# A change to a kernel

A Trainium2 kernel in raw Bass. Each change is traced through the code before it is run; then its result is given, and at the end why.

## The inputs

From the reference program:

~~~python
kernel_name = 'mk_adaln_d4_jaxref_r8_15a42c'
~~~

The reference program's inputs, by name, type and shape:

~~~text
L0_attn_x: float32 [16, 256, 256]
L0_attn_log_decay: float32 [16]
L0_attn_Wq: float32 [256, 256]
L0_attn_Wk: float32 [256, 256]
L0_attn_Wv: float32 [256, 256]
L0_attn_Wo: float32 [256, 256]
L0_attn_Wg1: float32 [256, 16]
L0_attn_Wg2: float32 [16, 256]
L0_attn_norm_w: float32 [256]
L0_ffn_lut: float32 [16]
L0_ffn_gate_idx: int32 [688, 256]
L0_ffn_up_idx: int32 [688, 256]
L0_ffn_down_idx: int32 [256, 688]
L0_c: float32 [16, 256]
L0_wmod: float32 [256, 1536]
L1_attn_Wq: float32 [256, 256]
L1_attn_Wk: float32 [256, 256]
L1_attn_Wv: float32 [256, 256]
L1_attn_Wo: float32 [256, 256]
L1_attn_lq1: float32 [8]
L1_attn_lk1: float32 [8]
L1_attn_lq2: float32 [8]
L1_attn_lk2: float32 [8]
L1_ffn_gate_w: float32 [8, 256]
L1_ffn_expert_w: float32 [8, 256, 256]
L1_ffn_expert_b: float32 [8, 256]
L1_c: float32 [16, 256]
L1_wmod: float32 [256, 1536]
L2_attn_B: float32 [128, 256]
L2_attn_C: float32 [256, 128]
L2_attn_D: float32 [256]
L2_ffn_weight: float32 [256, 256]
L2_ffn_lora_A: float32 [8, 16, 256]
L2_ffn_lora_B: float32 [8, 256, 16]
L2_ffn_router_w: float32 [8, 256]
L2_c: float32 [16, 256]
L2_wmod: float32 [256, 1536]
L3_attn_w_qkv: float32 [256, 768]
L3_attn_w_out: float32 [256, 256]
L3_attn_decay_param: float32 [16]
L3_ffn_select_weight: float32 [8, 256, 8]
L3_ffn_select_mean_diff: float32 [8, 256]
L3_ffn_imp_center: float32 [8]
L3_ffn_imp_slope: float32 [8]
L3_ffn_lora_update: float32 [8, 256, 8]
L3_ffn_lora_degen: float32 [8, 256, 8]
L3_ffn_bias_w: float32 [8, 256]
L3_ffn_debias_w: float32 [8, 256]
L3_c: float32 [16, 256]
L3_wmod: float32 [256, 1536]
~~~

## The kernel

This version passes the check below. Parts that the changes do not touch are left out, as marked.

~~~python
import math
from contextlib import ExitStack
import numpy as np
import concourse.bass as bass
from concourse import mybir
F32 = mybir.dt.float32
F32R = mybir.dt.float32r
BF16 = mybir.dt.bfloat16
I32 = mybir.dt.int32
ALU = mybir.AluOpType
ACT = mybir.ActivationFunctionType
AX = mybir.AxisListType
P = 128
B = 16
T = 256
TT = T // P
D = 256
KH = D // P
LAYERS = 4
SECTIONS = 6
LN_EPS = 1e-5
HEADS = 16
HD = D // HEADS
# ... lines 24 to 31 left out
NS = 64
LORA_SCALE = 2.0
PHASES = ["L0_attn", "L0_ffn", "L1_attn", "L1_ffn", "L2_attn", "L2_ffn", "L3_attn", "L3_ffn"]
# ... lines 35 to 52 left out
        self.sem, self.base, self.per = sem, base, per
# ... lines 54 to 60 left out
class Signals:
    def __init__(self, sig):
        self.stat_raw, self.stat, self.rstd_raw, self.rstd, self.xn = \
            sig("stat_raw"), sig("stat"), sig("rstd_raw"), sig("rstd"), sig("xn")
        self.xT, self.h, self.hfree, self.y, self.x = \
            sig("xT"), sig("h"), sig("hfree"), sig("y"), sig("x")
        self.acc, self.acc0, self.att, self.ax = \
            sig("acc"), sig("acc0"), sig("att"), sig("ax")
        self.bias_ps, self.clip, self.den_ps, self.e, self.ed = \
# ... lines 70 to 84 stand in the diff
        self.parts, self.pick, self.picked, self.prob, self.pv = \
            sig("parts"), sig("pick"), sig("picked"), sig("prob"), sig("pv")
        self.q, self.q_ps, self.qs, self.rden = sig("q"), sig("q_ps"), sig("qs"), sig("rden")
        self.rl, self.rn, self.rn_raw, self.rt, self.scan = \
            sig("rl"), sig("rn"), sig("rn_raw"), sig("rt"), sig("scan")
        self.score, self.se_ps, self.split, self.sq, self.state = \
            sig("score"), sig("se_ps"), sig("split"), sig("sq"), sig("state")
        self.state_ps, self.sumk, self.tk, self.u, self.unit_ps = \
            sig("state_ps"), sig("sumk"), sig("tk"), sig("u"), sig("unit_ps")
        self.v, self.v_ps, self.wx, self.wx_ps, self.y1 = \
            sig("v"), sig("v_ps"), sig("wx"), sig("wx_ps"), sig("y1")
        self.kv = sig("kv")
        self.wide, self.wide_ps = sig("wide"), sig("wide_ps")
        self.h_hi, self.h_lo, self.hid_hi, self.hid_lo = sig("h_hi"), sig("h_lo"), sig("hid_hi"), sig("hid_lo")
        self.y_ps, self.z, self.zT_ps, self.zr, self.zz = \
            sig("y_ps"), sig("z"), sig("zT_ps"), sig("zr"), sig("zz")
def slots(eng, slot, first, steady, last):
    lo, hi = steady
    assert lo % 2 == 0 and hi % 2 == 0 and hi > lo
    for i in range(first, lo):
# ... lines 105 to 110 left out
def layout(**inputs):
# ... lines 112 to 114 left out
    two = lambda w: np.ascontiguousarray(w.reshape(KH, P, -1).transpose(1, 0, 2))
    out = {"x": a["L0_attn_x"].reshape(B, TT, P, D)}
    out["c"] = np.ascontiguousarray(np.stack([two(a[f"L{i}_c"].T) for i in range(LAYERS)], 1))
    out["wmod"] = np.stack([a[f"L{i}_wmod"] for i in range(LAYERS)])
    ident = np.eye(P, dtype=f)
    out["ident"] = ident
# ... lines 121 to 150 left out
    out["ident_b"] = ident.astype(bf)
# ... lines 152 to 159 left out
    rows = lambda w: w.transpose(1, 0, 2).reshape(D, NS)
    out["l3_sw"] = two(rows(a["L3_ffn_select_weight"]))
    out["l3_up"] = two(np.concatenate([rows(a["L3_ffn_lora_update"]), np.zeros((D, E), f)], 1))
# ... lines 163 to 173 left out
def build(nc, ins, y_out, first=0, last=8):
    ctx = ExitStack()
    with ctx:
        def sem(name):
            return ctx.enter_context(nc.semaphore(name))
        taken = {}
        def sb(name, shape, dt=F32, stack=ctx):
            taken[stack] = taken.get(stack, 0) + math.prod(shape[1:]) * (2 if dt == BF16 else 4)
            return stack.enter_context(nc.sbuf_tensor(name, shape, dt))
        common = ["stat_raw", "stat", "rstd_raw", "rstd", "xn", "xT", "h", "hfree", "y", "x"]
        per_phase = {
            "L0_attn": {"q_ps": 1, "k_ps": 1, "v_ps": 1, "q": 1, "k": 1, "v": 1, "kg": 1,
                        "gate_ps": 1, "gate": 1, "score": 16, "prob": 16, "pv": 2, "oT": 1,
                        "otok_ps": 1, "u": 1, "sq": 1, "ms": 1, "rn_raw": 1, "rn": 1, "og": 1, "ogT_ps": 1, "ogT": 1,
                        "y_ps": 1, "bits": 1, "leaf": 1, "tree": 3, "pick": 1, "picked": 1},
            "L0_ffn": {"gate_ps": FT - 1, "gate": FT, "hid": FT, "hid_hi": FT, "hid_lo": FT, "h_hi": 1, "h_lo": 1, "y_ps": 1},
            "L1_ffn": {"logit_ps": 1, "lcopy": 1, "rt": 16, "ed": 1, "e": 1, "g": 1, "gT_ps": 1, "gT": 1,
                       "bias_ps": 1, "acc0": 1, "unit_ps": 7, "acc": 16, "h_hi": 1, "h_lo": 1},
            "L2_ffn": {"logit_ps": 1, "lcopy": 1, "rt": 16, "ed": 1, "e": 1, "g": 1, "gT_ps": 1, "gT": 1,
                       "wx_ps": 1, "wx": 1, "ax": 1, "y_ps": 1},
            "L1_attn": {"q_ps": 1, "k_ps": 1, "q": 1, "k": 1, "v": 1, "split": 4, "parts": 2, "max_ps": 24, "max": 24,
                        "msplit": 6, "mparts": 2, "mT_ps": 2, "mT": 2, "score": 24, "prob": 24, "pv": 4, "oT": 4,
                        "otok_ps": 4, "rl": 4, "u": 4, "att": 1, "sq": 1, "ms": 1, "rn_raw": 1, "rn": 1, "og": 1,
                        "ogT_ps": 1, "ogT": 1, "y_ps": 1},
# ... lines 198 to 204 stand in the diff
        names = common + sorted({n for d in per_phase.values() for n in d})
        sems = {n: sem(n) for n in names}
        ga_in = [sem("ga_in0"), sem("ga_in1")]
        base = {n: 0 for n in names}
        sigs = []
        for p in range(first, last):
# ... lines 211 to 216 left out
            return ga_in[b.par], v if b.reg is None else b.reg * 8 + v
        x_in = [sem("x_in_first"), sem("x_in_rest")]
        const_in = sem("const_in")
        idx_in = sem("idx_in")
        wmod_in = [sem(f"wmod_in{i}") for i in range(LAYERS)]
        table_in = sem("table_in")
# ... lines 223 to 229 stand in the diff
        scT = sb("scT", [P, LAYERS, KH, B])
        modT = sb("modT", [P, 2 * LAYERS, 2, KH, B])
        hT = [sb(f"hT{i}", [P, KH, T]) for i in range(2)]
        xn = [sb(f"xn{i}", [P, TT, D]) for i in range(2)]
        st6 = [sb(f"st6_{i}", [P, TT, 6]) for i in range(2)]
        mv = [sb(f"mv{i}", [P, TT, 2]) for i in range(2)]
# ... lines 236 to 251 left out
        ga_dram = nc.dram_tensor("ga_dram", (2 * LAYERS, B, D), F32, kind="Internal").ap()
        PS = ctx.enter_context(nc.psum_tensor("PS", [P, 8, 512], F32))
# ... lines 254 to 257 left out
        wbuf = lambda n, shape, k=2, dt=F32: [sb(f"{n}{i}", shape, dt, work) for i in range(k)]
# ... lines 259 to 265 left out
        l1_acc = wbuf("l1_acc", [P, TT, D])
# ... lines 267 to 271 left out
        l2_ax = wbuf("l2_ax", [P, T])
# ... lines 273 to 286 left out
        l3_mx, l3_ht, l3_oms = wbuf("l3_mx", [NS + E, T]), wbuf("l3_ht", [P, TT, D]), wbuf("l3_oms", [P, TT])
        l3_n, l3_z, l3_zz = sb("l3_n", [E, T], F32, work), sb("l3_z", [E, T], F32, work), sb("l3_zz", [NS + E, T], F32, work)
        l3_ez, l3_ee, l3_y1 = sb("l3_ez", [P, TT, E], F32, work), sb("l3_ee", [P, TT, E], F32, work), sb("l3_y1", [P, TT, D], F32, work)
        work.close()
        lut_lo = sb("lut_lo", [P, 2 * KH * INTER + FT * D])
        l2_dd_set = sem("l2_dd_set")
        ffn_size = max(taken[w] for w in taken if w is not ctx)
        beyond = ffn_size - 4 * (2 * KH * INTER + FT * D)
# ... lines 295 to 300 stand in the diff
        l2_b = sb("l2_b", [P, KH, P], F32, work)
        l2_c = sb("l2_c", [P, D], F32, work)
        l2_d = sb("l2_d", [P, KH], F32, work)
        l2_dd = sb("l2_dd", [P, KH, P], F32, work)
        l2_st = [sb(f"l2_st{i}", [P, T], F32, work) for i in range(2)]
        work.close()
        work = ExitStack()
# ... lines 308 to 311 left out
        u_sb, sq_sb, og_sb, ogT_sb = (sb("l0_" + n, [P, TT, D], F32, work) for n in ("u", "sq", "og", "ogT"))
        oT = sb("l0_oT", [P, KH, T], F32, work)
        ms_sb = sb("l0_ms", [P, TT * HEADS], F32, work)
        prob_a, prob_b = wbuf("l0_prob_a", [P, 4, 2, T]), wbuf("l0_prob_b", [P, 4, 2, P])
# ... lines 316 to 327 left out
        qT, kT = wbuf("l0_qT", [P, KH, 2, T]), wbuf("l0_kT", [P, KH, T])
        vpad = wbuf("l0_vpad", [P, TT, HEADS // 2, 4, HD])
        g1T = wbuf("l0_g1T", [HD, T])
        gate = wbuf("l0_gate", [P, TT, D])
# ... lines 332 to 342 left out
        l1_vpad, mparts = wbuf("l1_vpad", [P, TT, HEADS, 32]), wbuf("mparts", [P, TT, P], 2, BF16)
        qk32, qk_rest = sb("qk32", [P, 2, KH * T], F32, work), sb("qk_rest", [P, 2, KH * T], F32, work)
        early_h = taken[work]
        qk_parts = wbuf("qk_parts", [P, 3, 2, KH * T], 2, BF16)
        negmax = wbuf("negmax", [P, TT, 32])
        m_rest = sb("m_rest", [P, TT, 16], F32, work)
        maxT = wbuf("maxT", [48, T], 2, BF16)
        pw = [[wbuf(f"pw{i}_{pr}_", [P, 2, T]) for pr in range(2)] for i in range(2)]
        pz = [wbuf(f"pz{i}_", [P, 4, P]) for i in range(2)]
# ... lines 352 to 357 left out
        before = l0a_size + 512 - 4 * (6 * T + 4 * FT * T + 4 * KH * T)
        work = ExitStack()
        sb("before", [P, before // 4], F32, work)
        act_sb, hid = wbuf("l0f_act", [P, T], 3), wbuf("l0f_hid", [P, T], 3)
        hid_parts = wbuf("l0f_hid_parts", [P, 2, FT, T])
        l0_h_parts = wbuf("l0_h_parts", [P, 2, KH, T])
# ... lines 364 to 369 left out
        h_parts = wbuf("h_parts", [P, 2, KH, T])
# ... lines 371 to 377 left out
        l3_r, l3_e = wbuf("l3_r", [P, KH * T]), wbuf("l3_e", [P, KH * T])
        l3_qk = wbuf("l3_qk", [P, KH, T])
        l3_sk, l3_kv, l3_skv, l3_qs = (sb("l3_" + n, [P, KH, T], F32, work) for n in ("sk", "kv", "skv", "qs"))
        l3_num = wbuf("l3_num", [P, KH, T])
# ... lines 382 to 425 left out
        def ln_transpose(pe, pl, s, b):
# ... lines 427 to 429 left out
            for kh in range(KH):
                for t in range(TT):
                    last_ = pe.transpose(PS[:, 0, kh * T + t * P:kh * T + (t + 1) * P],
                                         xn[b.par][:, t, kh * P:(kh + 1) * P], ident[:, :])
            last_.then_inc(s.xT.sem, 1)
        def modulate(act, pl, s, b):
            sub = first + pl
# ... lines 437 to 439 left out
            for kh in range(KH):
                last_ = act.activation(hT[b.par][:, kh, :], PS[:, 0, kh * T:(kh + 1) * T], ACT.Identity,
                                       bias=modT[:, sub, 0, kh, bass.ds(b.n, 1)],
                                       scale=modT[:, sub, 1, kh, bass.ds(b.n, 1)])
            last_.then_inc(s.h.sem, 1)
        def gate_load(sp, pl, s, b):
            if has(pl, b - 2):
                sp.wait_ge(*s.y(b - 2))
            sp.dma_start(ga_sb[b.par][:, :], ga_dram[first + pl, bass.ds(b.n, 1), :].rearrange("a d -> (a d)")
# ... lines 449 to 458 left out
        def psum_free(pe, pl):
            if pl > 0:
                pe.wait_ge(*sigs[pl - 1].y(Idx(None, B - 1)))
            elif first > 0:
                mod_done(pe)
        def memory_free(eng, pl):
            if pl > 0:
                if first + pl == 1:
                    eng.wait_ge(*sigs[pl - 1].x(Idx(None, B - 1)))
            elif first > 0:
                mod_done(eng)
        def mod_done(eng):
            eng.wait_ge(ga_scr, 16 * LAYERS)
            eng.wait_ge(mod_sems["col"], LAYERS)
        begun = {}
        depth = lambda step, pl: (2 if step in (ln_stats, ln_rstd) else 1) + (1 if first + pl == 2 else 0)
# ... lines 475 to 482 left out
        def further(step, eng, pl, b):
            assert begun.get((step, pl), 0) == b
            step(eng, pl, sigs[pl], Idx(None, b))
            begun[step, pl] = b + 1
        M = mod_sems
        def early(step, eng):
            if first == 0:
                step(eng, 0, sigs[0], Idx(None, 0))
                begun[step, 0] = 1
# ... lines 492 to 523 stand in the diff
                g = PS[0:B, 1 + i, :].rearrange("p (s d) -> p s d", s=2)
                size, twice = y_sb[0][0:B], y_sb[1][0:B]
                if i:
                    dve.wait_ge(M["ga"], i)
                dve.tensor_scalar(twice, g, 0.0, 2.0, ALU.is_ge, ALU.mult).then_inc(M["both"], 1)
                dve.tensor_scalar(size, g, -1.0, None, ALU.mult).then_inc(M["sign"], 1)
                dve.wait_ge(M["sign"], i + 1)
                dve.tensor_tensor(size, size, g, ALU.max).then_inc(M["clip"], 1)
                dve.wait_ge(M["clip"], 2 * i + 1)
                dve.tensor_scalar(size, size, 0.25, None, ALU.max).then_inc(M["clip"], 1)
                dve.wait_ge(M["clip"], 2 * i + 2)
                dve.wait_ge(M["both"], i + 1)
                dve.scalar_tensor_tensor(g_out[i][:, :, :], twice, -1.0, size, ALU.add, ALU.mult).then_inc(M["ga"], 1)
                dve.wait_ge(M["col_ps"], i + 1)
                cols = PS[:, 5 + i % 3, 0:8 * B].rearrange("p (s c k) -> p s c k", s=2, c=2)
                to = modT[:, 2 * i:2 * i + 2, :, :, :].rearrange("p s c k b -> p s c (k b)")
                dve.tensor_copy(to[:, :, 0, :], cols[:, :, 0, :])
                dve.tensor_scalar(to[:, :, 1, :], cols[:, :, 1, :], 1.0, None, ALU.add).then_inc(M["col"], 1)
                if i == 0:
                    early(ln_stats, dve)
                    early(ln_apply, dve)
                    if first == 0:
                        dve.wait_ge(setup["exp"], 1)
                        dve.tensor_tensor(l0_decay[:, :, :], l0_decay[:, :, :],
                                          causal[:, :].unsqueeze(1).broadcast_to([P, HEADS, T]), ALU.mult).then_inc(setup["decay"], 1)
        def mod_sync(sp):
            for i in range(LAYERS):
                sp.wait_ge(M["ga"], i + 1)
                sp.dma_start(ga_dram[2 * i:2 * i + 2].rearrange("s b d -> b s d"), g_out[i][:, :, :]).then_inc(ga_scr, 16)
            sp.wait_ge(ga_scr, 16 * LAYERS)
        LOOP0 = (4, 14)
        def bank(i, rows=P):
            return PS[0:rows, i, :]
        JOBS = [(m, r, first_) for m in range(KH) for first_ in (True, False) for r in range(4)]
        N_JOBS = len(JOBS)
# ... lines 559 to 565 stand in the diff
                        last_ = pe.matmul(bank(bk)[:, m * T:(m + 1) * T], l0_w[n][:, kh, m * P:(m + 1) * P],
                                          hT[b.par][:, kh, :], start=kh == 0, stop=kh == 1)
                last_.then_inc(done.sem, 1)
            def project_q(b):
                pe.wait_ge(*s.h(b))
                if (b - 1).ok:
# ... lines 572 to 577 stand in the diff
                if (b - 2).ok:
                    pe.wait_ge(*s.u(b - 2))
                elif (b - 1).ok:
                    pe.wait_ge(*s.kg(b - 1))
                project_T(b, "k", 2, s.k_ps)
            def project_v(b):
                pe.wait_ge(*s.q(b))
# ... lines 585 to 589 left out
            def project_g1(b):
                pe.wait_ge(*s.k(b))
                for kh in range(KH):
                    last_ = pe.matmul(PS[0:HD, 2, 0:T], l0_wg1[:, kh, :], hT[b.par][:, kh, :], start=kh == 0, stop=kh == 1)
                last_.then_inc(s.hfree.sem, 1)
            def project_gate(b):
# ... lines 596 to 600 left out
                last_.then_inc(s.gate_ps.sem, 1)
            def scores(b, jobs):
                for j in jobs:
# ... lines 604 to 611 left out
                    rows_ = slice(32 * r, 32 * r + 32)
# ... lines 613 to 619 left out
            def values(b, m):
                pe.wait_ge(*s.prob(b, 8 * m + 8))
                if m == 0:
                    pe.wait_ge(*s.v(b))
                    if (b - 1).ok:
                        pe.wait_ge(*s.oT(b - 1))
                for kt in range(TT):
                    for side in range(2):
                        for r in range(4):
                            o = PS[32 * r:32 * r + 32, 7, m * T + kt * P:(m + 1) * T]
# ... lines 630 to 633 left out
            def by_token(b, i):
                pe.wait_ge(*s.oT(b))
# ... lines 636 to 639 left out
                for t in range(TT):
                    for m in range(KH):
                        last_ = pe.transpose(bank(2)[:, t * D + m * P:t * D + (m + 1) * P], oT[:, m, t * P:(t + 1) * P], ident[:, :])
                last_.then_inc(s.otok_ps.sem, 1)
            def normed_T(b, i):
                pe.wait_ge(*s.og(b))
                if i.ok:
                    pe.wait_ge(*s.kg(i))
                for kh in range(KH):
                    for t in range(TT):
                        last_ = pe.transpose(bank(2)[:, kh * T + t * P:kh * T + (t + 1) * P],
                                             og_sb[:, t, kh * P:(kh + 1) * P], ident[:, :])
# ... lines 652 to 659 left out
            def slot(i):
# ... lines 661 to 680 left out
                ahead(ln_transpose, pe, pl, i, 1)
# ... lines 682 to 695 left out
        def l0a_scalar(act, pl, s):
            memory_free(act, pl)
            act.wait_ge(setup["lut_step"], 1)
            act.wait_ge(M["col"], LAYERS)
# ... lines 700 to 707 left out
            def slot(i):
# ... lines 709 to 719 left out
                if i.ok:
# ... lines 721 to 728 left out
                    if d.ok:
                        act.wait_ge(*s.gate_ps(d))
                    act.activation(g1T[i.par][:, :], PS[0:HD, 2, 0:T], ACT.Copy).then_inc(s.kg.sem, 1)
                ahead(modulate, act, pl, i, 1)
                if d.ok:
# ... lines 734 to 736 left out
                    act.activation(ogT_sb[:, :, :].rearrange("p k t -> p (k t)"), bank(2), ACT.Copy).then_inc(s.ogT.sem, 1)
                if c.ok:
# ... lines 739 to 741 left out
                    act.activation(oT[:, :, :].rearrange("p m t -> p (m t)"), bank(7), ACT.Copy).then_inc(s.oT.sem, 1)
                if i.ok:
                    act.wait_ge(*s.gate_ps(i))
                    if d.ok:
                        act.wait_ge(*s.u(d))
                    act.activation(gate[i.par][:, :, :].rearrange("p t d -> p (t d)"), bank(1), ACT.Tanh, scale=0.5)\
                       .then_inc(s.gate.sem, 1)
# ... lines 749 to 753 left out
        def l0a_vector(dve, pl, s):
# ... lines 755 to 768 left out
            def choose(b, level):
# ... lines 770 to 775 left out
                both = l0_tree[:, :, :].rearrange("p (j a k) n -> p j a k n", a=2, k=1 << level - 1)
                dve.copy_predicated(both[:, :, 0, 0, :], l0_bits[:, level, :].unsqueeze(1).broadcast_to([P, n, SLICE]),
                                    both[:, :, 1, 0, :]).then_inc(s.tree.sem, 1)
            def chosen_hi(b):
                dve.wait_ge(*s.tree(b, 3))
                if not (b - 1).ok:
                    dve.wait_ge(M["ga"], LAYERS)
# ... lines 783 to 796 left out
            def slot(i):
                c, d = i - 1, i - 2
                if d.ok:
                    dve.wait_ge(*s.otok_ps(d))
                    dve.wait_ge(*s.gate(d))
                    if (d - 1).ok:
                        dve.wait_ge(*s.sq(d - 1))
                        dve.wait_ge(*s.og(d - 1))
                    dve.scalar_tensor_tensor(u_sb[:, :, :].rearrange("p t d -> p (t d)"),
                                             gate[d.par][:, :, :].rearrange("p t d -> p (t d)"), 1.0, bank(2),
# ... lines 807 to 820 left out
                if i.reg is None and i.off == 0:
                    dve.wait_ge(setup["decay"], 1)
                    dve.wait_ge(ga_scr, 16 * LAYERS)
# ... lines 824 to 831 left out
            def mean_square(b):
                dve.wait_ge(*s.sq(b))
                if (b - 1).ok:
                    dve.wait_ge(*s.og(b - 1))
# ... lines 836 to 840 left out
        def l0a_pool(pool, pl, s):
# ... lines 842 to 846 left out
            def group_norm(b):
# ... lines 848 to 854 left out
                pool.tensor_tensor(og_sb[:, :, :].rearrange("p t (h e) -> p (t h) e", e=HD),
                                   u_sb[:, :, :].rearrange("p t (h e) -> p (t h) e", e=HD),
                                   ms_sb[:, :].unsqueeze(2).broadcast_to([P, TT * HEADS, HD]), ALU.mult).then_inc(s.og.sem, 1)
            def slot(i):
# ... lines 859 to 862 left out
                if d.ok:
                    pool.wait_ge(*s.u(d))
                    pool.tensor_tensor(sq_sb[:, :, :], u_sb[:, :, :], u_sb[:, :, :], ALU.mult).then_inc(s.sq.sem, 1)
# ... lines 866 to 880 left out
        def l0f_tensor(pe, pl, s):
            psum_free(pe, pl)
            pe.wait_ge(*sigs[pl - 1].picked(Idx(None, B - 1)))
            def slot(i):
                if i.ok:
                    pe.wait_ge(*s.h_lo(i))
                    for m in range(FT):
                        r = rows_of(m)
                        if m >= 3:
                            pe.wait_ge(*s.hid(i, m - 2))
                        elif (i - 1).ok:
                            pe.wait_ge(*s.hid(i - 1, m + 4))
                        for n, w in enumerate((gate_w, up_w)):
                            for kh in range(KH):
                                last_ = matmul3(pe, PS[0:r, 1 + m % 3, n * T:(n + 1) * T], [x[:, kh, m * P:m * P + r] for x in w],
# ... lines 896 to 898 left out
                        else:
                            last_.then_inc(s.gate_ps.sem, 1)
                        if m == (1 if i.reg is None and i.off == B - 1 else 2):
                            ahead(ln_transpose, pe, pl, i, 1)
# ... lines 903 to 905 left out
                else:
                    ahead(ln_transpose, pe, pl, i, 1)
# ... lines 908 to 920 left out
        def l0f_wait_gu(eng, s, b, m):
            if m == FT - 1:
                eng.wait_ge(*s.hfree(b))
            else:
                eng.wait_ge(*s.gate_ps(b, m + 1))
        def l0f_scalar(act, pl, s):
            memory_free(act, pl)
            def slot(i):
                if i.ok:
                    for m in range(FT):
                        r = rows_of(m)
                        l0f_wait_gu(act, s, i, m)
                        if m >= 3:
                            act.wait_ge(*s.hid(i, m - 2))
                        elif (i - 1).ok:
                            act.wait_ge(*s.hid(i - 1, m + 4))
                        act.activation(act_sb[m % 3][0:r, :], PS[0:r, 1 + m % 3, 0:T], ACT.Silu).then_inc(s.gate.sem, 1)
                        if m == (1 if i.reg is None and i.off == B - 1 else 2):
                            ahead(modulate, act, pl, i, 1)
                        if i.reg is None and i.off == B - 1 and m in (3, 4):
                            l1a_first_eviction(act, sigs[pl + 1], m - 3)
                    if i.reg is None and i.off == B - 1:
                        l1a_first_eviction(act, sigs[pl + 1], 2)
                        further(modulate, act, pl + 1, 1)
                else:
                    ahead(modulate, act, pl, i, 1)
            slots(act, slot, -1, (4, 14), B - 1)
        def l0f_vector(dve, pl, s):
# ... lines 949 to 955 left out
            def slot(i):
# ... lines 957 to 959 left out
                if i.ok:
                    for m in range(FT):
                        r = rows_of(m)
                        dve.wait_ge(*s.gate(i, m + 1))
# ... lines 964 to 967 left out
                        dve.tensor_tensor(hid[m % 3][0:r, :], act_sb[m % 3][0:r, :], PS[0:r, 1 + m % 3, T:2 * T],
                                          ALU.mult).then_inc(s.hid.sem, 1)
# ... lines 970 to 973 left out
                        dve.wait_ge(*s.hid(i, m + 1))
                        split_hi(dve, hid_parts[i.par][0:r, 0, m, :], hid[m % 3][0:r, :]).then_inc(s.hid_hi.sem, 1)
# ... lines 976 to 983 left out
        def l0f_pool(pool, pl, s):
# ... lines 985 to 989 left out
            def slot(i):
                ahead(ln_rstd, pool, pl, i, 2)
                if i.ok:
                    for m in range(FT):
                        r = rows_of(m)
                        pool.wait_ge(*s.hid_hi(i, m + 1))
                        pool.tensor_tensor(hid_parts[i.par][0:r, 1, m, :].bitcast(F32R), hid[m % 3][0:r, :], hid_parts[i.par][0:r, 0, m, :],
# ... lines 997 to 1008 left out
        def l3a_tensor(pe, pl, s):
# ... lines 1010 to 1020 left out
            def denominators(b):
                pe.wait_ge(*s.qs(b))
                if (b - 1).ok:
                    pe.wait_ge(*s.clip(b - 1))
                for t in range(TT):
                    for m in range(KH):
                        at = t * HEADS + m * (P // HD)
                        last_ = pe.matmul(bank(6)[:, at:at + P // HD], l3_qs[:, m, t * P:(t + 1) * P], l3_head[:, :],
                                          start=True, stop=True)
                last_.then_inc(s.den_ps.sem, 1)
            def wide_T(b):
# ... lines 1032 to 1034 left out
                for m in range(KH):
                    for t in range(TT):
                        last_ = pe.transpose(bank(4)[:, m * T + t * P:m * T + (t + 1) * P],
                                             l3_wide[:, t, m * P:(m + 1) * P], ident[:, :])
# ... lines 1039 to 1048 left out
            def slot(i):
# ... lines 1050 to 1057 left out
                ahead(ln_transpose, pe, pl, i, 1)
# ... lines 1059 to 1063 left out
        def l3a_scalar(act, pl, s):
# ... lines 1065 to 1073 left out
            def widen(b):
# ... lines 1075 to 1077 left out
                act.activation(l3_wide[:, :, :].rearrange("p t (h e) -> p (t h) e", e=HD),
                               l3_den[:, :, :].rearrange("p t h -> p (t h)").unsqueeze(2).broadcast_to([P, TT * HEADS, HD]),
                               ACT.Copy).then_inc(s.wide.sem, 1)
            def slot(i):
                if i.ok:
# ... lines 1083 to 1087 left out
                    act.activation(l3_v[:, :], bank(3), ACT.Copy).then_inc(s.v.sem, 1)
                if (i - 1).ok:
                    widen(i - 1)
                ahead(modulate, act, pl, i, 1)
            slots(act, slot, -1, (6, 14), B)
        def l3a_vector(dve, pl, s):
            memory_free(dve, pl)
            def features(i, n, done, ready):
                dve.wait_ge(*ready(i))
                if n == 0 and (i - 1).ok:
                    dve.wait_ge(*s.num(i - 1))
# ... lines 1099 to 1101 left out
            def over_den(b):
# ... lines 1103 to 1106 left out
                dve.tensor_scalar(den, bank(6)[:, 0:TT * HEADS], EPS_DEN, None, ALU.max).then_inc(s.clip.sem, 1)
                dve.wait_ge(*s.clip(b))
                dve.reciprocal(den, den).then_inc(s.rden.sem, 1)
            def slot(i):
# ... lines 1111 to 1131 left out
                if (i - 1).ok:
                    b = i - 1
                    dve.wait_ge(*s.wide_ps(b))
                    dve.wait_ge(*s.num(b))
# ... lines 1136 to 1144 left out
        def l3a_pool(pool, pl, s):
            memory_free(pool, pl)
            def slot(i):
                ahead(ln_rstd, pool, pl, i, 2)
                if i.ok:
# ... lines 1150 to 1163 left out
                    pool.tensor_tensor(l3_num[b.par][:, :, :], l3_qk[0][:, :, :], l3_skv[:, :, :], ALU.mult).then_inc(s.num.sem, 1)
# ... lines 1165 to 1168 left out
        def logit_bank(pl):
            return bank(7 if PHASES[first + pl] == "L2_ffn" else 5)
# ... lines 1171 to 1207 left out
        def route_exp(act, pl, s, b):
            act.wait_ge(*s.ed(b))
            if PHASES[first + pl] == "L3_ffn":
# ... lines 1211 to 1213 left out
        def gates_T(pe, pl, s, b, bk):
# ... lines 1215 to 1217 left out
            for t in range(TT):
                last_ = pe.transpose(PS[0:E, bk, t * P:(t + 1) * P], rt_g[b.par][:, t, :], ident[:, :])
            last_.then_inc(s.gT_ps.sem, 1)
        def gates_T_copy(act, pl, s, b, bk):
            act.wait_ge(*s.gT_ps(b))
            act.activation(rt_gT[:, :], PS[0:E, bk, 0:T], ACT.Copy).then_inc(s.gT.sem, 1)
# ... lines 1224 to 1261 left out
        def l1f_tensor(pe, pl, s):
# ... lines 1263 to 1267 left out
            pe.wait_ge(*before.oT(last_b))
# ... lines 1269 to 1276 left out
            def slot(i):
                b = i
                if i.reg is None and i.off == 0:
                    logits(pe, pl, s, b, l1_gw)
                    pe.wait_ge(*before.y(last_b - 1))
                    further(ln_transpose, pe, pl, 1)
# ... lines 1283 to 1293 left out
                elif b.ok:
                    for u in range(8):
# ... lines 1296 to 1300 left out
                        if u == 3:
                            ahead(ln_transpose, pe, pl, i, 1)
# ... lines 1303 to 1305 left out
        def l1f_scalar(act, pl, s):
            copy_ogT, = left[act.engine]
            memory_free(act, pl)
            def slot(i):
                b = i
                if b.ok:
# ... lines 1312 to 1315 left out
                    act.activation(l1_acc[b.par][:, :, :].rearrange("p t d -> p (t d)"), bank(7), ACT.Copy).then_inc(s.acc0.sem, 1)
                if i.reg is None and i.off == 0:
                    copy_ogT()
                if i.reg is None and i.off == -1:
                    further(modulate, act, pl, 1)
                else:
                    ahead(modulate, act, pl, i, 1)
# ... lines 1323 to 1420 left out
        def l2f_scalar(act, pl, s):
            memory_free(act, pl)
            def slot(i):
# ... lines 1424 to 1428 left out
                if b.ok:
# ... lines 1430 to 1432 left out
                    act.activation(l2_wx[:, :], bank(2)[:, 0:T], ACT.Copy, scale=LORA_SCALE).then_inc(s.wx.sem, 1)
# ... lines 1434 to 1453 left out
        def l3f_tensor(pe, pl, s):
# ... lines 1455 to 1462 left out
            def slot(i):
                h = hT[i.par]
                if i.ok:
                    pe.wait_ge(*s.h(i))
                    if (i - 1).ok:
                        pe.wait_ge(*s.mx(i - 1))
# ... lines 1469 to 1472 left out
                    last_.then_inc(s.p_ps.sem, 1)
                if (i - 2).ok:
                    gates_T(pe, pl, s, i - 2, 6)
                if i.ok:
                    if (i - 1).ok:
                        pe.wait_ge(*s.ht(i - 1))
# ... lines 1479 to 1481 left out
                    last_.then_inc(s.htok_ps.sem, 1)
                ahead(ln_transpose, pe, pl, i, 1)
                if (i - 2).ok:
# ... lines 1485 to 1488 left out
                    pe.matmul(PS[0:NS + E, 7, 0:T], l3_e72[:, :], rt_gT[:, :], start=True, stop=True).then_inc(s.se_ps.sem, 1)
                if (i - 1).ok:
# ... lines 1491 to 1497 left out
                    last_.then_inc(s.zT_ps.sem, 1)
# ... lines 1499 to 1507 left out
                if i.ok:
                    pe.wait_ge(*s.sq(i))
# ... lines 1510 to 1518 left out
        def l3f_scalar(act, pl, s):
            memory_free(act, pl)
            act.wait_ge(setup["f_set"], 1)
            def slot(i):
                if i.ok:
# ... lines 1524 to 1527 left out
                    act.wait_ge(*s.p_ps(i))
                    act.activation(l3_sq[0:NS, :], PS[0:NS, 1, 0:T], ACT.Square, bias=l3_c1[:, 0:1]).then_inc(s.sq.sem, 1)
# ... lines 1530 to 1533 left out
                if i.ok:
                    if (i - 2).ok:
                        act.wait_ge(*s.zz(i - 2))
                    act.activation(l3_mx[i.par][:, :], PS[0:NS + E, 1, T:2 * T], ACT.Identity, bias=l3_c0[:, 0:1])\
                       .then_inc(s.mx.sem, 1)
                ahead(modulate, act, pl, i, 1)
                if i.ok:
                    act.wait_ge(*s.htok_ps(i))
                    if (i - 2).ok:
                        act.wait_ge(*s.y1(i - 2))
                    act.activation(l3_ht[i.par][:, :, :].rearrange("p t d -> p (t d)"), bank(2), ACT.Copy).then_inc(s.ht.sem, 1)
            slots(act, slot, -1, (4, 14), B + 1)
        def l3f_vector(dve, pl, s):
# ... lines 1547 to 1562 left out
            def slot(i):
                ahead(ln_apply, dve, pl, i, 1)
                if (i - 1).ok:
                    b = i - 1
                    dve.wait_ge(*s.hfree(b))
                    dve.tensor_scalar(l3_n[:, :], PS[0:E, 3, T:2 * T], l3_md2[:, 0:1], None, ALU.add).then_inc(s.zr.sem, 1)
                    dve.wait_ge(*s.zr(b, 1))
                    dve.reciprocal(l3_n[:, :], l3_n[:, :]).then_inc(s.zr.sem, 1)
                    dve.wait_ge(*s.zr(b, 2))
                    dve.tensor_tensor(l3_n[:, :], l3_n[:, :], PS[0:E, 3, 0:T], ALU.mult).then_inc(s.zr.sem, 1)
                    dve.wait_ge(*s.zr(b, 3))
                    if (b - 1).ok:
                        dve.wait_ge(*s.zT_ps(b - 1))
                    dve.tensor_scalar(l3_z[:, :], l3_n[:, :], l3_cs[:, 0:1], l3_cs[:, 1:2], ALU.subtract, ALU.mult).then_inc(s.z.sem, 1)
                if (i - 1).ok:
                    b = i - 1
                    dve.wait_ge(*s.zT_ps(b))
# ... lines 1580 to 1583 left out
                if (i - 2).ok:
# ... lines 1585 to 1588 left out
                    dve.tensor_tensor(l3_zz[:, :], PS[0:NS + E, 7, 0:T], l3_mx[b.par][:, :], ALU.mult).then_inc(s.zz.sem, 1)
# ... lines 1590 to 1647 left out
        def l1a_first_eviction(act, s, n):
            b = Idx(None, 0)
            act.wait_ge(*(s.k_ps, s.q_ps, s.hfree)[n](b))
            if n == 2:
                act.activation(l1_vpad[0][:, :, :, 0:HD].rearrange("p t h e -> p (t h) e"),
                               bank(7).rearrange("p (t e) -> p t e", e=HD), ACT.Copy).then_inc(s.v.sem, 1)
# ... lines 1654 to 1666 left out
        def l1a_tensor(pe, pl, s):
# ... lines 1668 to 1776 left out
            def values(b, o):
                pe.wait_ge(*s.prob(b, 6 * o + 6))
                if o:
                    pe.wait_ge(*s.oT(b, o))
                elif (b - 1).ok:
                    pe.wait_ge(*s.oT(b - 1))
# ... lines 1783 to 1792 left out
            def by_token(b, n):
                if n == 0:
                    pe.wait_ge(*s.oT(b))
# ... lines 1796 to 1802 left out
            def normed_T(b):
                pe.wait_ge(*s.og(b))
# ... lines 1805 to 1910 left out
        def l1a_scalar(act, pl, s):
# ... lines 1912 to 1915 left out
            def copy_maxT(b, half_):
# ... lines 1917 to 1919 left out
                act.activation(maxT[half_][:, :], PS[0:48, 0, :].bitcast(BF16)[:, 0:T], ACT.Copy).then_inc(s.mT.sem, 1)
# ... lines 1921 to 1930 left out
            def copy_oT(b, o):
# ... lines 1932 to 1934 left out
                act.activation(l1_oT[:, 2 * o:2 * o + 2, :].rearrange("p a t -> p (a t)"), bank(7), ACT.Copy).then_inc(s.oT.sem, 1)
            def copy_ogT(b):
                act.wait_ge(*s.ogT_ps(b))
                act.activation(l1_ogT[:, :, :].rearrange("p k t -> p (k t)"), bank(0), ACT.Copy).then_inc(s.ogT.sem, 1)
            def evict_qk(b, n, ps, done, scale):
# ... lines 1940 to 1945 left out
                act.activation(qk_parts[b.par][:, 0, n, :], bank(0), ACT.Copy, scale=scale).then_inc(done.sem, 1)
            def slot(i):
# ... lines 1948 to 1970 left out
                if c.ok and not first_done(c):
                    act.wait_ge(*s.hfree(c))
                    act.activation(l1_vpad[c.par][:, :, :, 0:HD].rearrange("p t h e -> p (t h) e"),
                                   bank(0).rearrange("p (t e) -> p t e", e=HD), ACT.Copy).then_inc(s.v.sem, 1)
# ... lines 1975 to 1985 left out
        def l1a_vector(dve, pl, s):
# ... lines 1987 to 2017 left out
            def subtract(b):
                dve.wait_ge(*s.u(b))
                if (b - 1).ok:
                    dve.wait_ge(*s.sq(b - 1))
# ... lines 2022 to 2028 left out
            def mean_square(b):
                dve.wait_ge(*s.sq(b))
                dve.tensor_reduce(l1_ms[:, :], l1_sq[:, :, :], AX.X, ALU.add).then_inc(s.ms.sem, 1)
            def norm(b):
# ... lines 2033 to 2035 left out
                dve.tensor_tensor(l1_og[:, :, :].rearrange("p t (h e) -> p (t h) e", e=HD), l1_att[:, :, :],
                                  l1_ms[:, :].unsqueeze(2).broadcast_to([P, TT * HEADS, HD]), ALU.mult).then_inc(s.og.sem, 1)
# ... lines 2038 to 2084 left out
        def l1a_pool(pool, pl, s):
# ... lines 2086 to 2106 left out
            def squares(b):
                pool.wait_ge(*s.att(b))
                pool.tensor_tensor(l1_sq[:, :, :], l1_att[:, :, :], l1_att[:, :, :], ALU.mult).then_inc(s.sq.sem, 1)
# ... lines 2110 to 2190 left out
        def l2a_scalar(act, pl, s):
            memory_free(act, pl)
            def slot(i):
                if i.ok:
# ... lines 2195 to 2197 left out
                    act.activation(l2_st[i.par][:, :], PS[:, 1, 0:T], ACT.Tanh).then_inc(s.state.sem, 1)
# ... lines 2199 to 2226 left out
        rows = lambda x: x.partition_broadcast(P)
# ... lines 2228 to 2246 left out
        def _(sp):
# ... lines 2248 to 2256 left out
            if first == 0:
                for to, src in weights[first]:
                    sp.dma_start(to, src).then_inc(w_in[first], 16)
            mod_sync(sp)
            if first:
                for to, src in weights[first]:
                    sp.dma_start(to, src).then_inc(w_in[first], 16)
            if first == 0:
                sp.wait_ge(M["col_ps"], LAYERS)
# ... lines 2266 to 2323 left out
def declare_and_build(nc, arrays, first=0, last=8):
# ... lines 2325 to 2335 left out
~~~

## The check

Each version is built for the chip and then run in the instruction-level simulator with its race detector on. The run must end, and the outputs must be finite and agree with the reference within bounds. A version can fail by a data race, a semaphore race, a deadlock, NaN or inf, wrong values, a read of memory that it has not written, or a refusal by the build. The simulator fills memory that was never written with NaN and refuses most reads of bytes that still belong to an earlier tile.

## Change 1, to the kernel above

~~~diff
--- before.py
+++ after.py
@@ -70,15 +70,15 @@
             sig("bias_ps"), sig("clip"), sig("den_ps"), sig("e"), sig("ed")
         self.ek, self.eq, self.g, self.gT, self.gT_ps = \
             sig("ek"), sig("eq"), sig("g"), sig("gT"), sig("gT_ps")
-        self.gate, self.gate_ps, self.hid, self.hsq, self.ht = \
-            sig("gate"), sig("gate_ps"), sig("hid"), sig("hsq"), sig("ht")
+        self.gate, self.gate_ps, self.hid, self.ht = \
+            sig("gate"), sig("gate_ps"), sig("hid"), sig("ht")
         self.htok_ps, self.k, self.k_ps, self.kg = sig("htok_ps"), sig("k"), sig("k_ps"), sig("kg")
         self.lcopy, self.logit_ps, self.mT, self.mT_ps, self.max = \
             sig("lcopy"), sig("logit_ps"), sig("mT"), sig("mT_ps"), sig("max")
         self.max_ps, self.mparts, self.ms, self.msplit, self.mx = \
             sig("max_ps"), sig("mparts"), sig("ms"), sig("msplit"), sig("mx")
-        self.n_ps, self.num, self.o, self.oT, self.og = \
-            sig("n_ps"), sig("num"), sig("o"), sig("oT"), sig("og")
+        self.num, self.o, self.oT, self.og = \
+            sig("num"), sig("o"), sig("oT"), sig("og")
         self.ogT, self.ogT_ps, self.oms, self.otok_ps, self.p_ps = \
             sig("ogT"), sig("ogT_ps"), sig("oms"), sig("otok_ps"), sig("p_ps")
         self.bits, self.leaf, self.tree = sig("bits"), sig("leaf"), sig("tree")
@@ -198,7 +198,7 @@
             "L3_attn": {"q_ps": 1, "k_ps": 1, "q": 1, "k": 1, "eq": 1, "ek": 1, "v": 1, "kv": 1, "scan": 1, "sumk": 1,
                         "num": 1, "qs": 1, "den_ps": 1, "clip": 1, "rden": 1, "wide": 1, "wide_ps": 1, "o": 1,
                         "y_ps": 1},
-            "L3_ffn": {"p_ps": 1, "htok_ps": 1, "hsq": 1, "sq": 1, "mx": 1, "ht": 1, "n_ps": 1, "zr": 3, "z": 1, "zT_ps": 1,
+            "L3_ffn": {"p_ps": 1, "htok_ps": 1, "sq": 1, "mx": 1, "ht": 1, "zr": 3, "z": 1, "zT_ps": 1,
                        "tk": 7, "ed": 1, "e": 1, "g": 1, "oms": 1, "gT_ps": 1, "gT": 1, "se_ps": 1, "zz": 1, "y_ps": 1, "y1": 2},
             "L2_attn": {"state_ps": 1, "state": 1},
         }
@@ -223,7 +223,7 @@
         ga_scr = sem("ga_scratch")
         w_in = [sem(f"w_in_{p}") for p in range(8)]
         out_done = sem("out_done")
-        mod_sems = {n: sem("mod_" + n) for n in ("silu", "rows_ps", "col_ps", "col", "sign", "clip", "both", "ga")}
+        mod_sems = {n: sem("mod_" + n) for n in ("silu", "rows_ps", "row", "col_ps", "col", "sign", "clip", "both", "ga")}
         X = sb("X", [P, B, TT, D])
         ident = sb("ident", [P, P])
         cT = sb("cT", [P, LAYERS, KH, B])
@@ -295,6 +295,7 @@
         work = ExitStack()
         wmod = [sb(f"wmod{i}", [P, KH, SECTIONS * D], F32, work) for i in range(LAYERS)]
         g_out = [sb(f"g_out{i}", [B, 2, D], F32, work) for i in range(LAYERS)]
+        mod_row = wbuf("mod_row", [P, 2, D])
         work.close()
         work = ExitStack()
         sb(f"beyond{len(taken)}", [P, beyond // 4], F32, work)
@@ -492,32 +493,50 @@
         def mod_tensor(pe):
             pe.wait_ge(const_in, 16 * n_const)
             pe.wait_ge(M["silu"], 1)
-            for i in range(LAYERS):
+            def rows(i):
                 w = wmod[i][:, :, :].rearrange("p k (s d) -> p k s d", s=SECTIONS)
                 pe.wait_ge(wmod_in[i], 16)
                 for kh in range(KH):
-                    last_ = pe.matmul(PS[0:B, 1 + i, :], scT[:, i, kh, :], w[:, kh, 2:SECTIONS:3, :],
-                                      start=kh == 0, stop=kh == KH - 1)
+                    for r, of in ((0, slice(2, SECTIONS, 3)), (64, slice(0, 2)), (96, slice(3, 5))):
+                        last_ = pe.matmul(PS[r:r + B, 1 + i, :], scT[:, i, kh, :], w[:, kh, of, :],
+                                          start=kh == 0, stop=kh == KH - 1)
                 last_.then_inc(M["rows_ps"], 1)
+            def columns(i):
+                pe.wait_ge(M["row"], i + 1)
                 if i >= 3:
                     pe.wait_ge(M["col"], i - 2)
-                for sub in range(2):
-                    for c in range(2):
-                        for m in range(KH):
-                            at = ((sub * 2 + c) * KH + m) * B
-                            for kh in range(KH):
-                                last_ = pe.matmul(PS[:, 5 + i % 3, at:at + B], w[:, kh, 3 * sub + c, m * P:(m + 1) * P], scT[:, i, kh, :],
-                                                  start=kh == 0, stop=kh == KH - 1)
+                for c in range(2):
+                    for m in range(KH):
+                        for sub in range(2):
+                            at, r = ((sub * 2 + c) * KH + m) * B, 64 + 32 * sub
+                            last_ = pe.transpose(PS[:, 5 + i % 3, at:at + B], mod_row[i % 2][r:r + B, c, m * P:(m + 1) * P],
+                                                 ident[r:r + B, r:r + B])
                 last_.then_inc(M["col_ps"], 1)
-                if i == 1:
-                    early(ln_transpose, pe)
+            rows(0)
+            columns(0)
+            rows(1)
+            early(ln_transpose, pe)
+            for i in range(2, LAYERS):
+                rows(i)
+                columns(i - 1)
+            columns(LAYERS - 1)
         def mod_scalar(act):
             act.wait_ge(const_in, 16 * n_const)
             act.activation(scT[:, :, :, :], cT[:, :, :, :], ACT.Silu).then_inc(M["silu"], 1)
             if first == 0:
                 l0a_tables(act)
-                act.wait_ge(M["col"], 1)
-            early(modulate, act)
+            def row(i):
+                act.wait_ge(M["rows_ps"], i + 1)
+                if i >= 2:
+                    act.wait_ge(M["col_ps"], i - 1)
+                for r in (64, 96):
+                    last_ = act.activation(mod_row[i % 2][r:r + B, :, :].rearrange("p c d -> p (c d)"), PS[r:r + B, 1 + i, :], ACT.Copy)
+                last_.then_inc(M["row"], 1)
+            for i in range(LAYERS):
+                row(i)
+                if i == 1 and first == 0:
+                    act.wait_ge(M["col"], 1)
+                    early(modulate, act)
         def mod_vector(dve):
             for i in range(LAYERS):
                 dve.wait_ge(M["rows_ps"], i + 1)
@@ -559,7 +578,7 @@
         def l0a_tensor(pe, pl, s):
             pe.wait_ge(w_in[0], 16 * len(weights[0]))
             pe.wait_ge(setup["pads"], 1)
-            pe.wait_ge(M["ga"], LAYERS)
+            pe.wait_ge(M["ga"], 2)
             def project_T(b, n, bk, done):
                 for m in range(KH):
                     for kh in range(KH):
@@ -572,6 +591,7 @@
                     pe.wait_ge(*s.gate(b - 1))
                 project_T(b, "q", 1, s.q_ps)
                 if not (b - 1).ok:
+                    pe.wait_ge(M["ga"], LAYERS)
                     pe.wait_ge(M["col"], LAYERS)
                     pe.wait_ge(setup["wo"], 1)
             def project_k(b):
~~~

### Trace

1. The hunks in order.
- Signals: `hsq` and `n_ps` are dropped.
- `per_phase["L3_ffn"]`: the same two names are dropped, so two semaphores fewer.
- `mod_sems`: gains `row`.
- SBUF: `mod_row`, two tiles [P, 2, D] fp32, in the stack of `wmod` and `g_out`.
- `mod_tensor`: `rows(i)` writes bank 1+i at partitions 0, 64 and 96. `columns(i)` transposes `mod_row` into bank 5+i%3. The order of issue changes.
- `mod_scalar`: `row(i)` copies partitions 64:80 and 96:112 of bank 1+i into `mod_row[i % 2]` and increments `row`. `early(modulate)` moves to after `row(1)`.
- `l0a_tensor`: the opening wait drops to `ga >= 2`.
- `project_q`: `ga >= LAYERS` is added after the first q projection.

2. Dropped signals. No printed line uses `s.hsq` or `s.n_ps`; `l3f_vector` waits on `s.hfree` before reading bank 3. Parts of L3_ffn are left out, and the printed lines give no fault.

3. Space. `mod_row` takes 2 × 512 × 4 = 4096 bytes per partition. The stack grows from 4 × 12288 + 4 × 2048 = 57344 to 61440 bytes. The total cannot be formed. `wbuf` is a lambda reading `work` at call time, so it allocates in the new stack.

4. `rows(i)` accumulation. Each output is [16, 512] fp32, one bank. The moving operand `w[:, kh, of, :]` is 2 × 256 columns. The starts 0, 64, 96 are quadrants 0, 2, 3. Could the `start=True` at r=64 clear the group at r=0? The Trainium skill's page "PSUM — Partial Sum Buffer" states that the zero region is the bank times the quadrants written, and that groups in different quadrants are independent. Each group therefore overwrites at kh=0 and adds at kh=1. All three use rows 0:128 and differ only by column tile, on disjoint partitions.

5. Values. Partitions 64:80 hold sections 0, 1 and partitions 96:112 hold sections 3, 4, which is 3·sub + c. For c=1, m=1, sub=1: at = (3·2+1)·16 = 112, r = 96, source `mod_row[96:112, 1, 128:256]`, section 4, upper half. The old code wrote section 3·1+1 = 4, m=1, at column 112. The layout matches. `ident[r:r + B, r:r + B]` is a 16×16 identity starting on the same partition as the data.

6. ScalarE against VectorE on bank 1+i. Both wait only on `rows_ps >= i + 1` and read together. VectorE reads `PS[0:B, 1 + i, :]`, quadrant 0; ScalarE reads quadrants 2 and 3. The same page measures different quadrants of one bank as clean. Both are reads of disjoint partitions, so this closes on the quadrant rule.

7. `mod_row` reuse. `columns(i)` waits `row >= i + 1`, after ScalarE has written both 16-partition blocks it reads. `row(2)` rewrites `mod_row[0]` after `col_ps >= 1`, and `row(3)` rewrites `mod_row[1]` after `col_ps >= 2`. Those increments sit on the last transpose of `columns(0)` and `columns(1)`. `columns(3)` reuses bank 5 after `col >= 1`. The buffer is ordered both ways.

8. Deadlock. PE order: rows0, columns0, rows1, early transpose, rows2, columns1, rows3, columns2, columns3. ScalarE order: tables, row0, row1, `col >= 1`, early modulate, row2, row3.
- columns0 needs row0, which needs rows0.
- VectorE gives `col` = 1, then runs the early `ln_stats` and `ln_apply`, then waits `setup["exp"]`. `l0a_tables` precedes row0; its body is left out.
- The early transpose needs `xn` from that VectorE step, and modulate needs `xT` from it, issued before rows2.
- columns1 needs row1, issued before modulate. columns2 needs row2, which needs rows2 and `col_ps >= 1`. columns3 needs row3, which needs rows3 and `col_ps >= 2`.
No cycle forms. Each semaphore has a single incrementing engine, and `row` ends at 4.

9. The weakened `ga` wait. `project_T(b, "q", 1, ...)` for b=0 writes all partitions of bank 1. VectorE's reads of `g` for i=0 precede `ga` = 1, covered by `ga >= 2`. ScalarE's read of bank 1 is covered by `row >= 1` in columns0. Bank 2 (k) and banks 3, 4 come after `ga >= 4` in `project_q`, provided `project_q` is first in the slot; that slot body is left out. ScalarE's reads of banks 2 to 4 end by `row >= 4`, which columns3 waited. Do q evictions land on bytes of `g_out` or `mod_row`? `l0a_scalar` still waits `col >= 4`, which follows `ga` = 4 and `col_ps` = 4. The q eviction's own waits are left out.

10. The transposes inside `columns(i)`, neighbour by neighbour. With `sub` innermost, the first eight instructions of columns0 are:
- c=0, m=0: r=64 into bank 5 columns 0:16, then r=96 into columns 64:80.
- c=0, m=1: r=64 into 16:32, then r=96 into 80:96.
- c=1, m=0: r=64 into 32:48, then r=96 into 96:112.
- c=1, m=1: r=64 into 48:64, then r=96 into 112:128.
Each contracts over 16 partitions and writes `PS[:, 5, ...]`, all 128 partitions. The page "TensorE: Matmul & The Clock Gate" states that the row tile follows the operands' start partition, and that matmuls in distinct row groups run concurrently, starting a few nanoseconds apart. Rows 64:80 and 96:112 are row groups 2 and 3. Does anything order them? No `wait_ge` stands between any two of the eight, and only `last_` increments. Program order on TensorE fixes start and completion order, but does not keep the writes apart in time.

11. Consequence. The PSUM page states that different row tiles cannot access one bank at the same time, that software must synchronise them, and that two such writes of one tiling mode into one bank and quadrant raise the collision error at four or more fp32 columns. Here each write is 16 columns, in all four quadrants of the same bank. Disjoint columns do not help, since the rule is by bank and quadrant. The old matmuls into this bank all used rows 0:128, a single row tile, so the conflict is new. It recurs in bank 6 (columns1), bank 7 (columns2) and bank 5 (columns3).

12. Weighing. Values, accumulation flags, `mod_row` ordering and the wait graph close. The operands start at 0, 64 or 96 and look legal, though a refusal of a partition-96 operand cannot be fully excluded. The alternating row-tile transposes into one PSUM bank occur on every schedule, first in columns0 into bank 5, before any phase begins. The forecast is a PSUM bank conflict reported as a data race. A lesser doubt is whether the detector models row tiles.

Verdict before the run: it fails with a data race (chance of passing: 22 in 100).

### Result

The version failed with a data race.

~~~text
PsumBankConflict: PSUM bank conflict (core 0): PE WRITE(PS) and the earlier PE WRITE(PS) both use PSUM bank 5, partitions 0-31, and nothing orders them: the earlier instruction is PE instruction #7 and engine PE is only synchronized with PE instructions through #6. PSUM collision: two Tensor Engine matmuls from different row tiles (stationary operands at SBUF partitions 64 and 96, tiling mode 32x128) write the same PSUM bank quadrant (partitions 0-127 and 0-127) without ordering. The PE array runs different row tiles of one tiling mode concurrently; on trn2 this is NRT error 1004 (PSUM_COLLISION) at 4 or more fp32 columns per matmul and silently wrong sums at 1-2 columns.
Prior Instruction I-10109 :  PE Matmult wait:S[mod_row]>=1 out=[dt.float32@PS_set+2560:[[4096, 128], [1, 16]]] in=[dt.float32@ident_set+8256:[[128, 16], [1, 16]], dt.float32@mod_row0_set+32768:[[512, 16], [1, 128]]] start_tensor_calc=True stop_tensor_calc=True is_transpose=True tile_size=(32, 128) tile_position=(64, 0) 
Current Instruction I-10110 :  PE Matmult out=[dt.float32@PS_set+2624:[[4096, 128], [1, 16]]] in=[dt.float32@ident_set+12384:[[128, 16], [1, 16]], dt.float32@mod_row0_set+49152:[[512, 16], [1, 128]]] start_tensor_calc=True stop_tensor_calc=True is_transpose=True tile_size=(32, 128) tile_position=(96, 0) 
~~~

## Trying a fix

Steps 10 and 11: I-10109 reads `mod_row0` at partition 64, I-10110 at 96, both writing bank 5 from `columns(0)`. The repair must put a completion wait between the row tiles; grouping by `sub` makes one wait per `columns(i)` enough, covering banks 6 and 7 too.

~~~diff
--- before.py
+++ after.py
@@ -224,5 +224,5 @@
         w_in = [sem(f"w_in_{p}") for p in range(8)]
         out_done = sem("out_done")
-        mod_sems = {n: sem("mod_" + n) for n in ("silu", "rows_ps", "row", "col_ps", "col", "sign", "clip", "both", "ga")}
+        mod_sems = {n: sem("mod_" + n) for n in ("silu", "rows_ps", "row", "half", "col_ps", "col", "sign", "clip", "both", "ga")}
         X = sb("X", [P, B, TT, D])
         ident = sb("ident", [P, P])
@@ -506,7 +506,10 @@
                 if i >= 3:
                     pe.wait_ge(M["col"], i - 2)
-                for c in range(2):
-                    for m in range(KH):
-                        for sub in range(2):
+                for sub in range(2):
+                    if sub:
+                        last_.then_inc(M["half"], 1)
+                        pe.wait_ge(M["half"], i + 1)
+                    for c in range(2):
+                        for m in range(KH):
                             at, r = ((sub * 2 + c) * KH + m) * B, 64 + 32 * sub
                             last_ = pe.transpose(PS[:, 5 + i % 3, at:at + B], mod_row[i % 2][r:r + B, c, m * P:(m + 1) * P],
~~~

The fourth transpose from partition 64 increments the new semaphore on completion, and TensorE waits for it before the first from partition 96. Counts 1 to 4 match `i + 1`, with one incrementing engine. Bank 5 is reused only after `col >= 1`. The semaphore total equals that before change 1, since two were dropped. The remaining risk is a hidden fault: `mod_row` lies beyond `g_out`, where left-out buffers of the first phase may overlap it, and `ga >= 2` opens that phase earlier. Chance of passing: 77 in 100.

The patched version passed the check.

The run confirms that one completion wait per `columns(i)` removes the conflict and that the feared overlap of `mod_row` and the lower `ga` wait brought no second fault; no run tested those lines alone, and the patched version was not run on a chip. The patch cures the fault. It gives up the overlap between the two row tiles' transposes and keeps the rest of the change. A wait is not the only possible repair, as the try's "must" suggests: giving each row tile its own PSUM bank would also meet the rule.

## Why change 1 failed

The deciding rule stands in the message and in the Trainium skill's page "PSUM — Partial Sum Buffer", which agree: different row tiles of one tiling mode run concurrently and must not write one bank × quadrant unordered. Before the change, the matmuls into these banks contracted over all 128 partitions, so they formed one row tile and queue order was enough. By that page a chip would raise `PSUM_COLLISION` at this width; this was not run on a chip.

The trace in hindsight. Steps 10 and 11 decided it, and they hold. The result settles both doubts of step 12: the build accepts partition-96 operands, and the detector models row tiles. The repeats in banks 6, 7 and 5 follow from the code but were not shown by a run, since the check of the failing version stopped at the first pair. Steps 2, 8 and 9 rested on left-out lines, and step 3 could form no total. Step 6 is inexact where it says that both engines wait only on `rows_ps`: from i = 1 VectorE also waits on `ga`, and from i = 2 ScalarE also waits on `col_ps`. Neither wait orders the two reads of bank 1+i, so the quadrant argument is still what closes the step. The patched version keeps the dropped signals, `mod_row`, the order of issue and the weakened `ga` wait of step 9, and it passed, so the check found no fault in them together. None was tested alone.

To carry over. When a change adds transposes or matmuls whose operands start on different 32-partition groups, list the PSUM bank and quadrant that each writes. Where two different row tiles of one tiling mode write the same bank and quadrant, put a wait on the earlier one's completion semaphore or an explicit drain between them, or give them separate banks; disjoint columns and TensorE program order do not suffice.
